# A change to a kernel

A Trainium2 kernel in Tile. Each change is traced through the code before it is run; then its result is given, and at the end why.

## The inputs

From the reference program:

~~~python
kernel_name = 'mk_adj_preln_d2_adj_512_4bbcff'
def setup_inputs(seed: int = 0):
    np.random.seed(seed)
    _w = jnp.asarray
    def _rec_inputs():
        import jax
        import jax.numpy as jnp
        _gk = jax.random.key(seed)
        x = -0.0003929 + 0.9999 * jax.random.normal(jax.random.fold_in(_gk, 1), (128, 128, 512), jnp.float32)
        _w = (1.0 + jnp.arange(128, dtype=jnp.float32)) ** -0.5
        _w = _w / _w.mean()
        _pij = jnp.clip(0.0625 * _w[:, None] * _w[None, :], 0.0, 1.0)
        _a = jax.random.uniform(jax.random.fold_in(_gk, 2), (128, 128)) < _pij
        _a = jnp.logical_or(_a, jnp.eye(128, dtype=bool))
        _af = _a.astype(jnp.float32)
        _af = _af * jax.random.uniform(jax.random.fold_in(_gk, 3), (128, 128), jnp.float32, 0.05, 1)
        adj = _af
        return x, adj
    x, adj = _rec_inputs()
    def _L0_gnn_setup():
        import jax, jax.numpy as jnp
        import numpy as np
        B, N, D, O = (8, 4096, 512, 512)
        key = jax.random.key(seed)
        k1, k2, k3, k4 = jax.random.split(key, 4)
        x = jax.random.normal(k1, (B, N, D), dtype=jnp.float32)
        adj = jax.random.uniform(k2, (N, N), dtype=jnp.float32)
        weight = jax.random.normal(k3, (D, O), dtype=jnp.float32) * 0.02
        bias = jax.random.normal(k4, (O,), dtype=jnp.float32) * 0.02
        return {'x': x, 'adj': adj, 'weight': weight, 'bias': bias}
    _L0_gnn_all = _L0_gnn_setup()
    _L0_gnn_in = {k: v for k, v in _L0_gnn_all.items() if k in ('weight', 'bias', )}
    del _L0_gnn_all
    def _L1_gnn_setup():
        import jax, jax.numpy as jnp
        import numpy as np
        B, N, D, H = (16, 1025, 512, 8)
        LN_EPS = 1e-05
        def _make_mask(key, n):
            n_proto = n - 1
            adj = jax.random.bernoulli(key, 0.03, (n_proto, n_proto)).astype(jnp.float32)
            adj = jnp.clip(adj + adj.T + jnp.eye(n_proto, dtype=jnp.float32), 0.0, 1.0)
            mask = jnp.zeros((n, n), dtype=jnp.float32)
            mask = mask.at[0, :].set(1.0).at[:, 0].set(1.0)
            mask = mask.at[1:, 1:].set(adj)
            return mask
        key = jax.random.key(seed)
        ks = jax.random.split(key, 7)
        s = 1.0 / np.sqrt(D)
        return {'x': jax.random.normal(ks[0], (B, N, D), dtype=jnp.float32), 'w_qkv': jax.random.uniform(ks[1], (D, 3 * D), dtype=jnp.float32, minval=-s, maxval=s), 'w_proj': jax.random.uniform(ks[2], (D, D), dtype=jnp.float32, minval=-s, maxval=s), 'b_proj': jnp.zeros((D,), dtype=jnp.float32), 'ln_gamma': jnp.ones((D,), dtype=jnp.float32), 'ln_beta': jnp.zeros((D,), dtype=jnp.float32), 'attn_mask': _make_mask(ks[3], N)}
    _L1_gnn_all = _L1_gnn_setup()
    _L1_gnn_in = {k: v for k, v in _L1_gnn_all.items() if k in ('w_qkv', 'w_proj', 'b_proj', 'ln_gamma', 'ln_beta', )}
    del _L1_gnn_all
    return {
        "x": x,
        "adj": adj,
        "L0_gnn_weight": _L0_gnn_in["weight"],
        "L0_gnn_bias": _L0_gnn_in["bias"],
        "L1_gnn_w_qkv": _L1_gnn_in["w_qkv"],
        "L1_gnn_w_proj": _L1_gnn_in["w_proj"],
        "L1_gnn_b_proj": _L1_gnn_in["b_proj"],
        "L1_gnn_ln_gamma": _L1_gnn_in["ln_gamma"],
        "L1_gnn_ln_beta": _L1_gnn_in["ln_beta"],
    }
~~~

## The kernel

This version passes the check below.

~~~python
import heapq
from contextlib import ExitStack
import concourse.bass as bass
import concourse.tile as tile
from concourse import mybir
from concourse.masks import make_identity
from concourse._compat import with_exitstack
F32 = mybir.dt.float32
AF = mybir.ActivationFunctionType
ALU = mybir.AluOpType
AX = mybir.AxisListType
P = 128
EPS = 1e-5
MASKED = 1e30
@with_exitstack
def kernel_body(
    ctx: ExitStack,
    tc: tile.TileContext,
    x: bass.AP,
    adj: bass.AP,
    w0: bass.AP,
    b0: bass.AP,
    w_qkv: bass.AP,
    w_proj: bass.AP,
    b_proj: bass.AP,
    gamma: bass.AP,
    beta: bass.AP,
    out: bass.AP,
):
    nc = tc.nc
    B, N, D = x.shape
    H = 8
    HD = D // H
    C = D // P
    G = 4
    Q, R = 4, 32
    F = D // 2
    assert N == P and HD * 2 == P and B % G == 0
    scale = HD ** -0.5
    const = ctx.enter_context(tc.tile_pool(name="const", bufs=1))
    work = ctx.enter_context(tc.tile_pool(name="work", bufs=2))
    stat = ctx.enter_context(tc.tile_pool(name="stat", bufs=8))
    dram = ctx.enter_context(tc.tile_pool(name="dram", bufs=3, space=bass.MemoryType.DRAM))
    psum = ctx.enter_context(tc.tile_pool(name="psum", bufs=1, space=bass.MemoryType.PSUM))
    ctx.enter_context(tc.manual_schedule())
    X, H0, YT, X1, X1D, H1, H1T, WQ, QKT, V, S, PT, OT, O, X1B, LEFT0, LEFT1, LEFT2 = ({} for _ in range(18))
    def load(i):
        X[i] = work.tile([P, D], F32, name="x", bufs=6)
        nc.sync.dma_start(out=X[i], in_=x[i])
    for i in range(2):
        load(i)
    adj_sb = const.tile([P, P], F32)
    nc.sync.dma_start(out=adj_sb, in_=adj)
    w0_sb = const.tile([P, 7, 2, F], F32)
    wp_sb = const.tile([P, 7, 2, F], F32)
    b0_b = const.tile([P, D], F32)
    bp_b = const.tile([P, D], F32)
    gamma_b = const.tile([P, D], F32)
    beta_b = const.tile([P, D], F32)
    def block(w, row, col):
        return w[row * F:(row + 1) * F, col:col + F].rearrange("(c p) o -> p c o", p=P)
    def load_square(w_sb, w):
        for k, row, col in ((0, 0, 0), (4, 0, F), (5, 1, 0), (3, 1, F)):
            nc.sync.dma_start(out=w_sb[:, k], in_=block(w, row, col))
    def broadcast(t, src):
        nc.sync.dma_start(out=t, in_=src.partition_broadcast(P))
    def combine(eng, b11, b12, b21, b22, t1, t2, t3, t4):
        eng.tensor_tensor(t1, b12, b11, op=ALU.subtract)
        eng.tensor_tensor(t2, b22, t1, op=ALU.subtract)
        eng.tensor_tensor(t3, b22, b12, op=ALU.subtract)
        eng.tensor_tensor(t4, b21, t2, op=ALU.subtract)
    def combine_square(eng, w):
        combine(eng, w[:, 0], w[:, 4], w[:, 5], w[:, 3], w[:, 1], w[:, 2], w[:, 4], w[:, 6])
    load_square(w0_sb, w0)
    for i in range(2, 4):
        load(i)
    broadcast(b0_b, b0)
    KINDS = range(3)
    def qkv_block(kind, row, col):
        return block(w_qkv, row, 2 * D + col * F if kind == 2 else col * D + kind * F)
    SUMS = {(kind, k): dram.tile([P, 2, F], F32, name=f"wt{kind}{k}", bufs=1) for kind in KINDS for k in (1, 2, 4, 6)}
    def combine_qkv(t, kind):
        bs, ts = ([work.tile([P, 2, 2, F], F32, name=n, bufs=1) for n in names] for names in (("sx", "pT"), ("s", "e")))
        bs, ts = ([t_[:, n] for t_ in ts_ for n in range(2)] for ts_ in (bs, ts))
        for n, b in enumerate(bs):
            nc.sync.dma_start(out=b, in_=qkv_block(kind, n // 2, n % 2))
        def sums():
            combine(nc.vector, *bs, *ts)
            for k, t_ in zip((1, 2, 4, 6), ts):
                nc.sync.dma_start(out=SUMS[kind, k], in_=t_)
        put(t, sums)
    def fetch(g, kind, k):
        t = WQ[g, kind, k] = work.tile([P, 2, F], F32, name="wq", bufs=5)
        plain = {0: (0, 0), 3: (1, 1), 5: (1, 0)}
        nc.sync.dma_start(out=t, in_=qkv_block(kind, *plain[k]) if k in plain else SUMS[kind, k])
    ident = const.tile([P, P], F32)
    make_identity(nc, ident)
    minus_half = const.tile([P, 1], F32)
    nc.vector.memset(minus_half, -0.5)
    adjT = const.tile([P, P], F32)
    maskb = const.tile([P, P], F32)
    def turn_adj():
        pa = psum.tile([P, P], F32, tag="at", name="pa", bufs=2)
        nc.tensor.transpose(pa, adj_sb, ident)
        nc.scalar.copy(adjT, pa)
    def make_mask():
        edge = const.tile([P, P], F32)
        some = const.tile([P, 1], F32)
        nc.vector.tensor_scalar(edge, adj_sb, 0.0, None, op0=ALU.not_equal)
        nc.vector.tensor_reduce(some, edge, AX.X, ALU.max)
        nc.vector.reciprocal(some, some)
        nc.vector.tensor_scalar(some, some, 0.0, None, op0=ALU.mult)
        nc.vector.tensor_scalar(edge, edge, 1.0, MASKED, op0=ALU.subtract, op1=ALU.mult)
        nc.vector.tensor_scalar(maskb, edge, some, None, op0=ALU.add)
    def stats_of(src):
        st = stat.tile([P, nc.vector.BN_STATS_DIM], F32, name="st")
        nc.vector.bn_stats(st, src)
        mv = stat.tile([P, nc.vector.BN_AGGR_DIM], F32, name="mv")
        nc.vector.bn_aggr(mv, st)
        ve = stat.tile([P, 1], F32, name="ve")
        nc.vector.tensor_scalar(ve, mv[:, 1:2], EPS, None, op0=ALU.add)
        rs = stat.tile([P, 1], F32, name="rs")
        nc.gpsimd.tensor_tensor(rs, ve, minus_half, op=ALU.pow)
        return mv[:, 0:1], rs
    def relu_norm(dst, src, mean, rs):
        shift = stat.tile([P, 1], F32, name="shift")
        nc.vector.tensor_scalar(shift, mean, rs, -1.0, op0=ALU.mult, op1=ALU.mult)
        nc.scalar.activation(dst, src, AF.Relu, bias=shift, scale=rs)
    def exchange(t, dst, src):
        w = src.shape[2]
        d = dram.tile([P, Q, w], F32, name=f"d{w}")
        nc.sync.dma_start(out=d, in_=src)
        put(t + 3, exchange_back, dst, d)
    def exchange_back(dst, d):
        for q in range(Q):
            nc.sync.dma_start(out=dst[q * R:(q + 1) * R, :, :],
                              in_=d[:, q, :].rearrange("(n r) w -> r n w", n=Q))
    def left_factors(t, gap, a11, a12, a21, a22, name):
        s1, s2, s3, s4 = (work.tile(list(a11.shape), F32, name=f"{name}{k}", bufs=1) for k in range(4))
        def combine(k, *a):
            put(t + k * gap, lambda: nc.gpsimd.tensor_tensor(*a[:3], op=a[3]))
        combine(0, s1, a21, a22, ALU.add)
        combine(1, s2, s1, a11, ALU.subtract)
        combine(2, s4, a12, s2, ALU.subtract)
        combine(3, s3, a11, a21, ALU.subtract)
        return a11, s1, s2, s4, s3, a12, a22
    PLAN = (("x", "start", 0), ("y", "start", 3), ("x", "start", 1), ("y", "add", 1), ("x", "add", 3),
            ("z", "add", 0), ("x", "start", 2))
    def seven(tags, product, start, results, after):
        banks = {}
        for k, (b, how, n) in enumerate(PLAN):
            t = yield
            first = k in (0, 1, 5)
            if first:
                banks[b] = psum.tile([P, 2, F], F32, tag=tags[b], name=f"p{tags[b]}", bufs=2 if b == "z" else 1)
            product(k, banks[b], first, k in (3, 5, 6))
            if how == "start":
                put(t + after, start, n, banks[b])
            else:
                put(t + after, add, results[n], banks[b])
    def add(c, p):
        nc.vector.tensor_tensor(c, p.rearrange("p a f -> p (a f)")[:, :c.shape[1]] if len(c.shape) == 2 else p, c,
                                op=ALU.add)
    def norm0(i, t):
        x_ = X[i]
        h0 = H0[i] = work.tile([P, D], F32, name="h0", bufs=2)
        mv, rs = stats_of(x_)
        put(t + 3.5, relu_norm, h0, x_, mv, rs)
        put(t + 5, lambda: nc.gpsimd.tensor_tensor(x_, x_, b0_b, op=ALU.add))
    def mix(i, t):
        p = psum.tile([P, C, P], F32, tag="at", name="pmix", bufs=2)
        for c in range(C):
            nc.tensor.matmul(p[:, c, :], lhsT=H0[i][:, c * P:(c + 1) * P], rhs=adjT, start=True, stop=True)
        del H0[i]
        if i % 2 == 0:
            YT[i // 2] = work.tile([P, C, 2, P], F32, name="yT")
        put(t + 1, nc.scalar.copy, YT[i // 2][:, :, i % 2, :], p)
    def pair_left(j, t, src, left, name):
        y = src.pop(j)
        left[j] = left_factors(t, 1.7, y[:, 0:2, 0, :], y[:, 2:4, 0, :], y[:, 0:2, 1, :], y[:, 2:4, 1, :], name)
    def pair_chain(left, w_sb, tiles, addend):
        def product(k, p, first, last):
            for c in range(2):
                nc.tensor.matmul(p[:, 0, :], lhsT=left[k][:, c, :], rhs=w_sb[:, k, c, :], start=first and c == 0,
                                 stop=last and c == 1, skip_group_check=True)
        results = [t[:, n * F:(n + 1) * F] for t in tiles for n in range(2)]
        def start(n, p):
            nc.vector.tensor_tensor(results[n], p[:, 0, :], addend[n // 2][:, n % 2 * F:(n % 2 + 1) * F], op=ALU.add)
        return seven({"x": "d0", "y": "d1", "z": "z"}, product, start, results, 1.0)
    def layer0(j):
        for b in (2 * j, 2 * j + 1):
            X1[b] = work.tile([P, D], F32, name="x1", bufs=3)
        return pair_chain(LEFT0.pop(j), w0_sb, (X1[2 * j], X1[2 * j + 1]), (X.pop(2 * j), X.pop(2 * j + 1)))
    def norm1(i, t):
        put(t + 3.5, norm1_out, i, t + 3.5, *stats_of(X1[i]))
    def norm1_out(i, t, mean, rs):
        h1 = work.tile([P, Q, C, R], F32, name="h1")
        relu_norm(h1.rearrange("p q c r -> p c q r"), X1[i].rearrange("p (c q r) -> p c q r", c=C, q=Q),
                  mean, rs)
        H1[i] = work.tile([P, Q, C * R], F32, name="h1x")
        exchange(t + 1.5, H1[i], h1.rearrange("p q c r -> p q (c r)"))
        nc.gpsimd.tensor_tensor(X1[i], X1[i], beta_b, op=ALU.add)
        X1D[i] = dram.tile([P, D], F32, name="x1d", bufs=16)
        nc.sync.dma_start(out=X1D[i], in_=X1.pop(i))
    def flip(i):
        g, j = divmod(i, G)
        if j == 0:
            H1T[g] = work.tile([P, C, G, P], F32, name="h1T")
        nc.vector.transpose(H1T[g][:, :, j, :].rearrange("p c (q r) -> p q c r", q=Q),
                            H1.pop(i).rearrange("p q (c r) -> p q c r", c=C))
    def group_left(g, t):
        h = H1T.pop(g)
        LEFT1[g] = left_factors(t, 2.8, h[:, 0:2, 0:2, :], h[:, 2:4, 0:2, :], h[:, 0:2, 2:4, :], h[:, 2:4, 2:4, :], "hsum")
    def qkv(g, kind):
        if kind == 0:
            QKT[g] = [work.tile([P, 2 * C, 2, P], F32, name="qkT", bufs=3) for _ in range(2)]
        if kind == 2:
            V[g] = [work.tile([P, 2, D], F32, name="v", bufs=3) for _ in range(2)]
            results = [t[:, :, n * F:(n + 1) * F] for t in V[g] for n in range(2)]
        else:
            results = [t[:, n * C + 2 * kind:n * C + 2 * kind + 2].rearrange("p m b n -> p m (b n)")
                       for t in QKT[g] for n in range(2)]
        def product(k, p, first, last):
            left, w = LEFT1[g][k], WQ.pop((g, kind, k))
            for half in range(2):
                for c in range(2):
                    if kind == 2:
                        lhsT, rhs = left[:, c, half, :], w[:, c, :]
                    else:
                        lhsT, rhs = w[:, c, half * P:(half + 1) * P], left[:, c].rearrange("p b n -> p (b n)")
                    nc.tensor.matmul(p[:, half, :], lhsT=lhsT, rhs=rhs, start=first and half == 0 and c == 0,
                                     stop=last and c == 1, skip_group_check=True)
        def start(n, p):
            nc.scalar.copy(results[n], p)
        odd = (3 * g + kind) % 2
        return seven({"x": f"c{odd}", "y": f"c{1 - odd}", "z": "z"}, product, start, results, 1.9)
    def scores(i, t):
        g, j = divmod(i, G)
        qk = QKT[g][j // 2]
        ps = [psum.tile([P, C, P], F32, tag="at", name=f"ps{e}", bufs=2) for e in range(2)]
        for c in range(C):
            for e in range(2):
                r = slice(e * HD, (e + 1) * HD)
                nc.tensor.matmul(ps[e][:, c, :], lhsT=qk[r, c, j % 2, :], rhs=qk[r, C + c, j % 2, :],
                                 start=True, stop=True)
        put(t + 1.2, softmax_mask, i, t + 1.2, ps)
    def softmax_mask(i, t, ps):
        s = work.tile([P, 2 * C, P], F32, name="s", bufs=1)
        m4 = maskb.unsqueeze(1).to_broadcast([P, C, P])
        for e in range(2):
            nc.vector.tensor_tensor(s[:, e * C:(e + 1) * C, :], ps[e], m4, op=ALU.add)
        mx = stat.tile([P, H], F32, name="mx")
        nc.vector.tensor_reduce(mx, s, AX.X, ALU.max)
        nc.vector.tensor_scalar(mx, mx, -scale, None, op0=ALU.mult)
        put(t + 3, softmax_exp, i, t + 3, s, mx)
    def softmax_exp(i, t, s, shift):
        e = work.tile([P, Q, H, R], F32, name="e", bufs=1)
        sm = stat.tile([P, H], F32, name="sm")
        def exps(heads):
            for h in heads:
                nc.scalar.activation(e[:, :, h, :], s[:, h, :].rearrange("p (q r) -> p q r", q=Q), AF.Exp,
                                     bias=shift[:, h:h + 1], scale=scale, accum_out=sm[:, h:h + 1])
        exps(range(H // 2))
        put(t + 2, exps, range(H // 2, H))
        put(t + 4.2, softmax_divide, i, t + 4.2, e, sm)
    def softmax_divide(i, t, e, sm):
        nc.vector.reciprocal(sm, sm)
        nc.gpsimd.tensor_tensor(e, e, sm.unsqueeze(1).unsqueeze(3).to_broadcast([P, Q, H, R]), op=ALU.mult)
        S[i] = work.tile([P, Q, H * R], F32, name="sx", bufs=1)
        exchange(t + 2, S[i], e.rearrange("p q h r -> p q (h r)"))
    def flip_probs(i):
        PT[i] = work.tile([P, 2 * C, P], F32, name="pT", bufs=1)
        nc.vector.transpose(PT[i].rearrange("p h (q r) -> p q h r", q=Q),
                            S.pop(i).rearrange("p q (h r) -> p q h r", h=H))
    def attend(i, t):
        v = V[i // G][i % G // 2][:, i % 2, :]
        p = psum.tile([P, C, P], F32, tag="at", name="po", bufs=2)
        for c in range(C):
            for e in range(2):
                h = (2 * c + e) * HD
                nc.tensor.matmul(p[e * HD:(e + 1) * HD, c, :], lhsT=v[:, h:h + HD],
                                 rhs=PT[i][:, e * C + c, :], start=True, stop=True)
        del PT[i]
        if i % 2 == 0:
            OT[i // 2] = work.tile([P, C, 2, P], F32, name="oT")
        put(t + 1.2, nc.scalar.copy, OT[i // 2][:, :, i % 2, :], p)
    def project(j):
        for b in (2 * j, 2 * j + 1):
            O[b] = work.tile([P, D], F32, name="o", bufs=3)
        return pair_chain(LEFT2.pop(j), wp_sb, (O[2 * j], O[2 * j + 1]), (bp_b, bp_b))
    def reload(i):
        X1B[i] = work.tile([P, D], F32, name="x1b", bufs=2)
        nc.sync.dma_start(out=X1B[i], in_=X1D.pop(i))
    def finish(i, t):
        o = O.pop(i)
        mean, rs = stats_of(o)
        t_ = work.tile([P, D], F32, name="t", bufs=2)
        nc.vector.scalar_tensor_tensor(t_, o, mean, gamma_b, op0=ALU.subtract, op1=ALU.mult)
        nc.gpsimd.tensor_tensor(o, o, X1B.pop(i), op=ALU.add)
        put(t + 6, finish_out, i, t_, rs, o)
    def finish_out(i, t_, rs, o):
        nc.vector.scalar_tensor_tensor(t_, t_, rs, o, op0=ALU.mult, op1=ALU.add)
        nc.sync.dma_start(out=out[i], in_=t_)
    SLOT, FILL, DRAIN = 18.2, 7.0, 10.0
    BEGIN, END = -3, B - 3
    later, count = [], [0]
    def put(t, f, *a):
        count[0] += 1
        heapq.heappush(later, (t, count[0], f, a))
    def when(i, part):
        n = SLOT if BEGIN <= i < END else FILL if i < BEGIN else DRAIN
        s = (i * SLOT if BEGIN <= i <= END else BEGIN * SLOT + (i - BEGIN) * FILL if i < BEGIN
             else END * SLOT + (i - END) * DRAIN)
        return s + part * n
    def at(i, part, f, n, top=B, timed=True):
        if 0 <= n < top:
            t = when(i, part)
            put(t, f, n, *((t,) if timed else ()))
    def run(make, times):
        c = []
        def step(t, k):
            if k == 0:
                c.append(make())
                next(c[0])
            try:
                c[0].send(t)
            except StopIteration:
                pass
        for k, t in enumerate(times):
            put(t, step, t, k)
    PAIR = (0.155, 0.30, 0.40, 0.54, 0.685, 0.79, 0.935)
    for i in range(-11, B + 4):
        at(i, 0.0, load, i + 13, timed=False)
        at(i, 0.0, scores, i)
        at(i, 0.35, mix, i + 10)
        at(i, 0.45, flip_probs, i - 1, timed=False)
        at(i, 0.52, norm0, i + 11)
        at(i, 0.735, attend, i - 1)
        if i % 2 == 0:
            j = (i + 8) // 2
            if 0 <= j < B // 2:
                put(when(i - 1, 0.35) + 2, pair_left, j, when(i - 1, 0.35) + 2, YT, LEFT0, "ysum")
                run(lambda j=j: layer0(j), [when(i, p) for p in PAIR])
                at(i, 0.97, norm1, 2 * j)
                at(i + 1, 0.3, norm1, 2 * j + 1)
            for b in (i + 6, i + 7):
                at(i, 0.57 + 0.05 * (b % 2), flip, b, timed=False)
        else:
            j = (i - 3) // 2
            if 0 <= j < B // 2:
                put(when(i - 1, 0.735) + 2, pair_left, j, when(i - 1, 0.735) + 2, OT, LEFT2, "osum")
                run(lambda j=j: project(j), [when(i, p) for p in PAIR])
                at(i, 0.5, reload, 2 * j, timed=False)
                at(i, 0.8, reload, 2 * j + 1, timed=False)
                at(i, 0.97, finish, 2 * j)
                at(i + 1, 0.3, finish, 2 * j + 1)
    steps = []
    for g in range(B // G):
        i = g * G - 3
        put(when(i - 1, 0.72), group_left, g, when(i - 1, 0.72))
        times = [when(i + n, p) for n in range(G) for p in (0.06, 0.205, 0.445, 0.59, 0.84) + ((0.97,) if n == 3 else ())]
        for kind in KINDS:
            run(lambda g=g, kind=kind: qkv(g, kind), times[7 * kind:7 * kind + 7])
        steps += [(t, g, n // 7, n % 7) for n, t in enumerate(times)]
    for n, (t, *a) in enumerate(steps):
        put(steps[n - 4][0] + 0.1 if n >= 4 else t - 10, fetch, *a)
    put(when(-10, 0.3), combine_square, nc.vector, w0_sb)
    put(when(-10, 0.2), turn_adj)
    put(when(-8, 0.9), make_mask)
    for kind, t in enumerate((when(-9, 0.2), when(-4, 0.0), when(-2, 0.1))):
        put(t, combine_qkv, t + 7, kind)
    put(when(-6, 0.5), load_square, wp_sb, w_proj)
    for t, src in ((beta_b, beta), (bp_b, b_proj), (gamma_b, gamma)):
        put(when(-8, 0.5), broadcast, t, src)
    put(when(-1, 0.5), combine_square, nc.gpsimd, wp_sb)
    while later:
        t, _, f, a = heapq.heappop(later)
        f(*a)
_INS = ["x", "adj", "L0_gnn_weight", "L0_gnn_bias", "L1_gnn_w_qkv", "L1_gnn_w_proj", "L1_gnn_b_proj",
        "L1_gnn_ln_gamma", "L1_gnn_ln_beta"]
_OUTS = [((128, 128, 512), "float32")]
def kernel(**inputs):
    import numpy as _np
    import concourse.bacc as _bacc
    import concourse.tile as _tile
    from concourse import mybir as _mybir
    from concourse.bass_utils import run_bass_kernel_spmd as _run
    nc = _bacc.Bacc("TRN2", target_bir_lowering=False, num_devices=1)
    arrays, args = {}, []
    for name in _INS:
        a = _np.ascontiguousarray(inputs[name])
        arrays[f"in_{name}_dram"] = a
        args.append(nc.dram_tensor(f"in_{name}_dram", a.shape, _mybir.dt.from_np(a.dtype), kind="ExternalInput").ap())
    for i, (shape, dtype) in enumerate(_OUTS):
        dt = _mybir.dt.from_np(_np.dtype(dtype))
        args.append(nc.dram_tensor(f"out_{i}_dram", shape, dt, kind="ExternalOutput").ap())
    with _tile.TileContext(nc) as tc:
        kernel_body(tc, *args)
    r = _run(nc, [arrays], core_ids=[0])
    got = tuple(r.results[0][f"out_{i}_dram"] for i in range(len(_OUTS)))
    return got[0]
~~~

## The check

Each version is built for the chip and then run in the instruction-level simulator with its race detector on. The run must end, and the outputs must be finite and agree with the reference within bounds. A version can fail by a data race, a semaphore race, a deadlock, NaN or inf, wrong values, a read of memory that it has not written, or a refusal by the build. The simulator fills memory that was never written with NaN and refuses most reads of bytes that still belong to an earlier tile. Tile gives a tile its slot at its first write; tiles of one tag take their slots in the order in which the code first writes them, while other ready work may be reordered; a deadlock over slots is found when the kernel is built.

## Change 1, to the kernel above

~~~diff
--- before.py
+++ after.py
@@ -80,7 +80,8 @@
         return block(w_qkv, row, 2 * D + col * F if kind == 2 else col * D + kind * F)
     SUMS = {(kind, k): dram.tile([P, 2, F], F32, name=f"wt{kind}{k}", bufs=1) for kind in KINDS for k in (1, 2, 4, 6)}
     def combine_qkv(t, kind):
-        bs, ts = ([work.tile([P, 2, 2, F], F32, name=n, bufs=1) for n in names] for names in (("sx", "pT"), ("s", "e")))
+        bs, ts = ([work.tile([P, 2, 2, F], F32, name=n, bufs=bufs) for n, bufs in names]
+                  for names in ((("sx", 1), ("pT", 2)), (("s", 2), ("e", 1))))
         bs, ts = ([t_[:, n] for t_ in ts_ for n in range(2)] for ts_ in (bs, ts))
         for n, b in enumerate(bs):
             nc.sync.dma_start(out=b, in_=qkv_block(kind, n // 2, n % 2))
@@ -95,12 +96,12 @@
         nc.sync.dma_start(out=t, in_=qkv_block(kind, *plain[k]) if k in plain else SUMS[kind, k])
     ident = const.tile([P, P], F32)
     make_identity(nc, ident)
-    minus_half = const.tile([P, 1], F32)
+    minus_half = const.tile([P, 2], F32)
     nc.vector.memset(minus_half, -0.5)
     adjT = const.tile([P, P], F32)
     maskb = const.tile([P, P], F32)
     def turn_adj():
-        pa = psum.tile([P, P], F32, tag="at", name="pa", bufs=2)
+        pa = psum.tile([P, P], F32, tag="at", name="pa", bufs=4)
         nc.tensor.transpose(pa, adj_sb, ident)
         nc.scalar.copy(adjT, pa)
     def make_mask():
@@ -112,25 +113,25 @@
         nc.vector.tensor_scalar(some, some, 0.0, None, op0=ALU.mult)
         nc.vector.tensor_scalar(edge, edge, 1.0, MASKED, op0=ALU.subtract, op1=ALU.mult)
         nc.vector.tensor_scalar(maskb, edge, some, None, op0=ALU.add)
-    def stats_of(src):
-        st = stat.tile([P, nc.vector.BN_STATS_DIM], F32, name="st")
-        nc.vector.bn_stats(st, src)
-        mv = stat.tile([P, nc.vector.BN_AGGR_DIM], F32, name="mv")
-        nc.vector.bn_aggr(mv, st)
-        ve = stat.tile([P, 1], F32, name="ve")
-        nc.vector.tensor_scalar(ve, mv[:, 1:2], EPS, None, op0=ALU.add)
-        rs = stat.tile([P, 1], F32, name="rs")
+    def stats_of(pair):
+        mv = stat.tile([P, 2, nc.vector.BN_AGGR_DIM], F32, name="mv")
+        for n, src in enumerate(pair):
+            st = stat.tile([P, nc.vector.BN_STATS_DIM], F32, name="st")
+            nc.vector.bn_stats(st, src)
+            nc.vector.bn_aggr(mv[:, n], st)
+        ve = stat.tile([P, 2], F32, name="ve")
+        nc.vector.tensor_scalar(ve, mv[:, :, 1], EPS, None, op0=ALU.add)
+        rs = stat.tile([P, 2], F32, name="rs")
         nc.gpsimd.tensor_tensor(rs, ve, minus_half, op=ALU.pow)
-        return mv[:, 0:1], rs
-    def relu_norm(dst, src, mean, rs):
-        shift = stat.tile([P, 1], F32, name="shift")
-        nc.vector.tensor_scalar(shift, mean, rs, -1.0, op0=ALU.mult, op1=ALU.mult)
-        nc.scalar.activation(dst, src, AF.Relu, bias=shift, scale=rs)
+        shift = stat.tile([P, 2], F32, name="shift")
+        def shifts():
+            nc.vector.scalar_tensor_tensor(shift, mv[:, :, 0], -1.0, rs, op0=ALU.mult, op1=ALU.mult)
+        return shifts, [dict(bias=shift[:, n:n + 1], scale=rs[:, n:n + 1]) for n in range(2)]
     def exchange(t, dst, src):
         w = src.shape[2]
         d = dram.tile([P, Q, w], F32, name=f"d{w}")
         nc.sync.dma_start(out=d, in_=src)
-        put(t + 3, exchange_back, dst, d)
+        put(t, exchange_back, dst, d)
     def exchange_back(dst, d):
         for q in range(Q):
             nc.sync.dma_start(out=dst[q * R:(q + 1) * R, :, :],
@@ -152,33 +153,40 @@
             t = yield
             first = k in (0, 1, 5)
             if first:
-                banks[b] = psum.tile([P, 2, F], F32, tag=tags[b], name=f"p{tags[b]}", bufs=2 if b == "z" else 1)
+                banks[b] = psum.tile([P, 2, F], F32, tag=tags[b], name="pz" if b == "z" else f"p{tags[b]}",
+                                      bufs=4 if b == "z" else 1)
             product(k, banks[b], first, k in (3, 5, 6))
             if how == "start":
-                put(t + after, start, n, banks[b])
+                put(t + after[k], start, n, banks[b])
             else:
-                put(t + after, add, results[n], banks[b])
+                put(t + after[k], add, results[n], banks[b])
     def add(c, p):
         nc.vector.tensor_tensor(c, p.rearrange("p a f -> p (a f)")[:, :c.shape[1]] if len(c.shape) == 2 else p, c,
                                 op=ALU.add)
-    def norm0(i, t):
-        x_ = X[i]
-        h0 = H0[i] = work.tile([P, D], F32, name="h0", bufs=2)
-        mv, rs = stats_of(x_)
-        put(t + 3.5, relu_norm, h0, x_, mv, rs)
-        put(t + 5, lambda: nc.gpsimd.tensor_tensor(x_, x_, b0_b, op=ALU.add))
+    def norm0(j, t):
+        pair = 2 * j, 2 * j + 1
+        shifts, args = stats_of([X[i] for i in pair])
+        put(t + 3, shifts)
+        def relu(i, arg):
+            h0 = H0[i] = work.tile([P, D], F32, name="h0", bufs=2)
+            nc.scalar.activation(h0, X[i], AF.Relu, **arg)
+        def bias(x_):
+            nc.gpsimd.tensor_tensor(x_, x_, b0_b, op=ALU.add)
+        for i, arg in zip(pair, args):
+            put(h0_at(i), relu, i, arg)
+            put(h0_at(i) + 2, bias, X[i])
     def mix(i, t):
-        p = psum.tile([P, C, P], F32, tag="at", name="pmix", bufs=2)
+        p = psum.tile([P, C, P], F32, tag="at", name="pmix", bufs=4)
         for c in range(C):
             nc.tensor.matmul(p[:, c, :], lhsT=H0[i][:, c * P:(c + 1) * P], rhs=adjT, start=True, stop=True)
         del H0[i]
         if i % 2 == 0:
             YT[i // 2] = work.tile([P, C, 2, P], F32, name="yT")
         put(t + 1, nc.scalar.copy, YT[i // 2][:, :, i % 2, :], p)
-    def pair_left(j, t, src, left, name):
+    def pair_left(j, t, gap, src, left, name):
         y = src.pop(j)
-        left[j] = left_factors(t, 1.7, y[:, 0:2, 0, :], y[:, 2:4, 0, :], y[:, 0:2, 1, :], y[:, 2:4, 1, :], name)
-    def pair_chain(left, w_sb, tiles, addend):
+        left[j] = left_factors(t, gap, y[:, 0:2, 0, :], y[:, 2:4, 0, :], y[:, 0:2, 1, :], y[:, 2:4, 1, :], name)
+    def pair_chain(left, w_sb, tiles, addend, x, y):
         def product(k, p, first, last):
             for c in range(2):
                 nc.tensor.matmul(p[:, 0, :], lhsT=left[k][:, c, :], rhs=w_sb[:, k, c, :], start=first and c == 0,
@@ -186,21 +194,28 @@
         results = [t[:, n * F:(n + 1) * F] for t in tiles for n in range(2)]
         def start(n, p):
             nc.vector.tensor_tensor(results[n], p[:, 0, :], addend[n // 2][:, n % 2 * F:(n % 2 + 1) * F], op=ALU.add)
-        return seven({"x": "d0", "y": "d1", "z": "z"}, product, start, results, 1.0)
+        return seven({"x": x, "y": y, "z": "at"}, product, start, results, [1.0] * 7)
     def layer0(j):
         for b in (2 * j, 2 * j + 1):
             X1[b] = work.tile([P, D], F32, name="x1", bufs=3)
-        return pair_chain(LEFT0.pop(j), w0_sb, (X1[2 * j], X1[2 * j + 1]), (X.pop(2 * j), X.pop(2 * j + 1)))
-    def norm1(i, t):
-        put(t + 3.5, norm1_out, i, t + 3.5, *stats_of(X1[i]))
-    def norm1_out(i, t, mean, rs):
+        return pair_chain(LEFT0.pop(j), w0_sb, (X1[2 * j], X1[2 * j + 1]), (X.pop(2 * j), X.pop(2 * j + 1)),
+                          "d0", "d1")
+    def norm1(j, t):
+        pair = 2 * j, 2 * j + 1
+        shifts, args = stats_of([X1[i] for i in pair])
+        put(t + 3, shifts)
+        for n, (i, arg) in enumerate(zip(pair, args)):
+            put(t + 3 + n, norm1_out, i, t + 3 + n, arg)
+    def norm1_out(i, t, arg):
         h1 = work.tile([P, Q, C, R], F32, name="h1")
-        relu_norm(h1.rearrange("p q c r -> p c q r"), X1[i].rearrange("p (c q r) -> p c q r", c=C, q=Q),
-                  mean, rs)
+        nc.scalar.activation(h1.rearrange("p q c r -> p c q r"), X1[i].rearrange("p (c q r) -> p c q r", c=C, q=Q),
+                             AF.Relu, **arg)
         H1[i] = work.tile([P, Q, C * R], F32, name="h1x")
-        exchange(t + 1.5, H1[i], h1.rearrange("p q c r -> p q (c r)"))
+        exchange(t + 4.5, H1[i], h1.rearrange("p q c r -> p q (c r)"))
+        put(t + 1.5, keep_x1, i)
+    def keep_x1(i):
         nc.gpsimd.tensor_tensor(X1[i], X1[i], beta_b, op=ALU.add)
-        X1D[i] = dram.tile([P, D], F32, name="x1d", bufs=16)
+        X1D[i] = dram.tile([P, D], F32, name="x1d", bufs=20)
         nc.sync.dma_start(out=X1D[i], in_=X1.pop(i))
     def flip(i):
         g, j = divmod(i, G)
@@ -210,7 +225,7 @@
                             H1.pop(i).rearrange("p q (c r) -> p q c r", c=C))
     def group_left(g, t):
         h = H1T.pop(g)
-        LEFT1[g] = left_factors(t, 2.8, h[:, 0:2, 0:2, :], h[:, 2:4, 0:2, :], h[:, 0:2, 2:4, :], h[:, 2:4, 2:4, :], "hsum")
+        LEFT1[g] = left_factors(t, 4, h[:, 0:2, 0:2, :], h[:, 2:4, 0:2, :], h[:, 0:2, 2:4, :], h[:, 2:4, 2:4, :], "hsum")
     def qkv(g, kind):
         if kind == 0:
             QKT[g] = [work.tile([P, 2 * C, 2, P], F32, name="qkT", bufs=3) for _ in range(2)]
@@ -233,26 +248,31 @@
         def start(n, p):
             nc.scalar.copy(results[n], p)
         odd = (3 * g + kind) % 2
-        return seven({"x": f"c{odd}", "y": f"c{1 - odd}", "z": "z"}, product, start, results, 1.9)
+        after = [1.9] * 7
+        if kind == 2:
+            after[1] = 6.2
+        return seven({"x": f"c{odd}", "y": f"c{1 - odd}", "z": "at"}, product, start, results, after)
     def scores(i, t):
         g, j = divmod(i, G)
         qk = QKT[g][j // 2]
-        ps = [psum.tile([P, C, P], F32, tag="at", name=f"ps{e}", bufs=2) for e in range(2)]
+        ps = [psum.tile([P, C, P], F32, tag="at", name=f"ps{e}", bufs=4) for e in range(2)]
         for c in range(C):
             for e in range(2):
                 r = slice(e * HD, (e + 1) * HD)
                 nc.tensor.matmul(ps[e][:, c, :], lhsT=qk[r, c, j % 2, :], rhs=qk[r, C + c, j % 2, :],
                                  start=True, stop=True)
-        put(t + 1.2, softmax_mask, i, t + 1.2, ps)
-    def softmax_mask(i, t, ps):
-        s = work.tile([P, 2 * C, P], F32, name="s", bufs=1)
+        put(t + 1, softmax_mask, i, ps)
+    def softmax_mask(i, ps):
+        s = work.tile([P, 2 * C, P], F32, name="s", bufs=2)
         m4 = maskb.unsqueeze(1).to_broadcast([P, C, P])
         for e in range(2):
             nc.vector.tensor_tensor(s[:, e * C:(e + 1) * C, :], ps[e], m4, op=ALU.add)
+        put(softmax_at(i), softmax_max, i, softmax_at(i), s)
+    def softmax_max(i, t, s):
         mx = stat.tile([P, H], F32, name="mx")
         nc.vector.tensor_reduce(mx, s, AX.X, ALU.max)
         nc.vector.tensor_scalar(mx, mx, -scale, None, op0=ALU.mult)
-        put(t + 3, softmax_exp, i, t + 3, s, mx)
+        put(t + 1.4, softmax_exp, i, t + 1.4, s, mx)
     def softmax_exp(i, t, s, shift):
         e = work.tile([P, Q, H, R], F32, name="e", bufs=1)
         sm = stat.tile([P, H], F32, name="sm")
@@ -267,14 +287,14 @@
         nc.vector.reciprocal(sm, sm)
         nc.gpsimd.tensor_tensor(e, e, sm.unsqueeze(1).unsqueeze(3).to_broadcast([P, Q, H, R]), op=ALU.mult)
         S[i] = work.tile([P, Q, H * R], F32, name="sx", bufs=1)
-        exchange(t + 2, S[i], e.rearrange("p q h r -> p q (h r)"))
+        exchange(max(t + 5, read_at(i)), S[i], e.rearrange("p q h r -> p q (h r)"))
     def flip_probs(i):
-        PT[i] = work.tile([P, 2 * C, P], F32, name="pT", bufs=1)
+        PT[i] = work.tile([P, 2 * C, P], F32, name="pT", bufs=2)
         nc.vector.transpose(PT[i].rearrange("p h (q r) -> p q h r", q=Q),
                             S.pop(i).rearrange("p q (h r) -> p q h r", h=H))
     def attend(i, t):
         v = V[i // G][i % G // 2][:, i % 2, :]
-        p = psum.tile([P, C, P], F32, tag="at", name="po", bufs=2)
+        p = psum.tile([P, C, P], F32, tag="at", name="po", bufs=4)
         for c in range(C):
             for e in range(2):
                 h = (2 * c + e) * HD
@@ -286,36 +306,36 @@
         put(t + 1.2, nc.scalar.copy, OT[i // 2][:, :, i % 2, :], p)
     def project(j):
         for b in (2 * j, 2 * j + 1):
-            O[b] = work.tile([P, D], F32, name="o", bufs=3)
-        return pair_chain(LEFT2.pop(j), wp_sb, (O[2 * j], O[2 * j + 1]), (bp_b, bp_b))
+            O[b] = work.tile([P, D], F32, name="o", bufs=4)
+        return pair_chain(LEFT2.pop(j), wp_sb, (O[2 * j], O[2 * j + 1]), (bp_b, bp_b), "d1", "d0")
     def reload(i):
         X1B[i] = work.tile([P, D], F32, name="x1b", bufs=2)
         nc.sync.dma_start(out=X1B[i], in_=X1D.pop(i))
-    def finish(i, t):
-        o = O.pop(i)
-        mean, rs = stats_of(o)
-        t_ = work.tile([P, D], F32, name="t", bufs=2)
-        nc.vector.scalar_tensor_tensor(t_, o, mean, gamma_b, op0=ALU.subtract, op1=ALU.mult)
-        nc.gpsimd.tensor_tensor(o, o, X1B.pop(i), op=ALU.add)
-        put(t + 6, finish_out, i, t_, rs, o)
-    def finish_out(i, t_, rs, o):
-        nc.vector.scalar_tensor_tensor(t_, t_, rs, o, op0=ALU.mult, op1=ALU.add)
-        nc.sync.dma_start(out=out[i], in_=t_)
-    SLOT, FILL, DRAIN = 18.2, 7.0, 10.0
-    BEGIN, END = -3, B - 3
+    def finish(j, t):
+        pair = 2 * j, 2 * j + 1
+        shifts, args = stats_of([O[i] for i in pair])
+        put(t + 3, shifts)
+        for n, (i, arg) in enumerate(zip(pair, args)):
+            put(t + 1 + 3 * n, lambda i=i: nc.gpsimd.tensor_tensor(X1B[i], X1B[i], O[i], op=ALU.add))
+            put(t + 3 + 3 * n, finish_out, i, t + 3 + 3 * n, arg)
+    def finish_out(i, t, arg):
+        n = work.tile([P, D], F32, name="t", bufs=2)
+        nc.scalar.activation(n, O.pop(i), AF.Identity, **arg)
+        put(t + 1.5, lambda: nc.gpsimd.tensor_tensor(n, n, gamma_b, op=ALU.mult))
+        put(t + 3, finish_last, i, n, X1B.pop(i))
+    def finish_last(i, n, x1):
+        nc.gpsimd.tensor_tensor(n, n, x1, op=ALU.add)
+        nc.sync.dma_start(out=out[i], in_=n)
+    SLOT, FILL = 17.8, 7.0
+    BEGIN, LAST = -3, B - G
     later, count = [], [0]
     def put(t, f, *a):
         count[0] += 1
         heapq.heappush(later, (t, count[0], f, a))
-    def when(i, part):
-        n = SLOT if BEGIN <= i < END else FILL if i < BEGIN else DRAIN
-        s = (i * SLOT if BEGIN <= i <= END else BEGIN * SLOT + (i - BEGIN) * FILL if i < BEGIN
-             else END * SLOT + (i - END) * DRAIN)
-        return s + part * n
-    def at(i, part, f, n, top=B, timed=True):
-        if 0 <= n < top:
-            t = when(i, part)
-            put(t, f, n, *((t,) if timed else ()))
+    def when(i, us):
+        if i < BEGIN:
+            return BEGIN * SLOT + (i - BEGIN + us / SLOT) * FILL
+        return i * SLOT + us
     def run(make, times):
         c = []
         def step(t, k):
@@ -328,51 +348,85 @@
                 pass
         for k, t in enumerate(times):
             put(t, step, t, k)
-    PAIR = (0.155, 0.30, 0.40, 0.54, 0.685, 0.79, 0.935)
-    for i in range(-11, B + 4):
-        at(i, 0.0, load, i + 13, timed=False)
-        at(i, 0.0, scores, i)
-        at(i, 0.35, mix, i + 10)
-        at(i, 0.45, flip_probs, i - 1, timed=False)
-        at(i, 0.52, norm0, i + 11)
-        at(i, 0.735, attend, i - 1)
-        if i % 2 == 0:
-            j = (i + 8) // 2
-            if 0 <= j < B // 2:
-                put(when(i - 1, 0.35) + 2, pair_left, j, when(i - 1, 0.35) + 2, YT, LEFT0, "ysum")
-                run(lambda j=j: layer0(j), [when(i, p) for p in PAIR])
-                at(i, 0.97, norm1, 2 * j)
-                at(i + 1, 0.3, norm1, 2 * j + 1)
-            for b in (i + 6, i + 7):
-                at(i, 0.57 + 0.05 * (b % 2), flip, b, timed=False)
+    def scores_at(i):
+        if i < LAST:
+            return when(i - i % 2, 2 + i % 2)
+        return when(LAST, 2) + (i - LAST) * 8.5
+    def softmax_at(i):
+        if i < LAST and i % 2:
+            return when(i, 0.5)
+        return scores_at(i) + 3
+    def h0_at(i):
+        return when(i - 11 - i % 2, 13.2 if i % 2 else 12)
+    def read_at(i):
+        return when(i + 1, 9) if i < LAST and i % 2 else 0
+    def flip_at(i):
+        if i < LAST:
+            return when(i + 1, 15) if i % 2 else when(i + 2, 7.4)
+        return scores_at(i) + 20.5
+    def attend_at(i):
+        if i < LAST:
+            return when(min(i - i % 2 + 4, LAST + 1), i % 2)
+        return scores_at(i) + 22
+    def stage(t, f, n, *a, bound=B):
+        if 0 <= n < bound:
+            put(t, f, n, *a)
+    PAIR = ((5.6, 8.2, 10.8, 12.5, 15.0, 15.9, 18.5), (3.2, 5.8, 8.4, 10.1, 12.7, 13.5, 16.1))
+    GROUP = (3.9, 6.5, 9.05, 13.3, 16.75), (1.5, 4.1, 6.7, 11.0, 14.4)
+    for i in range(-11, B):
+        stage(when(i, 0), load, i + 13)
+        t = when(i, (11.6, 9.2)[i % 2])
+        stage(t, mix, i + 10, t)
+        if i % 2:
+            stage(t - 4, norm0, (i + 11) // 2, t - 4, bound=B // 2)
+        if i >= 0:
+            put(scores_at(i), scores, i, scores_at(i))
+            put(flip_at(i), flip_probs, i)
+            put(attend_at(i), attend, i, attend_at(i))
+    idle = when(LAST, 13)
+    for j in range(B // 2):
+        a, b = 2 * j, 2 * j + 1
+        i = a - 8
+        t = when(i - 1, 12)
+        put(t, pair_left, j, t, 2.5, YT, LEFT0, "ysum")
+        run(lambda j=j: layer0(j), [when(i, p) for p in PAIR[0]])
+        t = when(i, PAIR[0][6]) + 1.5
+        put(t, norm1, j, t)
+        put(when(i + 2, 7.5), flip, a)
+        put(when(i + 2, 9), flip, b)
+        i = a + 5
+        t = attend_at(b) + 2
+        put(t, pair_left, j, t, 3.4 if i < LAST else 1, OT, LEFT2, "osum")
+        if i < LAST:
+            times = [when(i, p) for p in PAIR[1]]
+            end = when(i + 1, 1.2)
         else:
-            j = (i - 3) // 2
-            if 0 <= j < B // 2:
-                put(when(i - 1, 0.735) + 2, pair_left, j, when(i - 1, 0.735) + 2, OT, LEFT2, "osum")
-                run(lambda j=j: project(j), [when(i, p) for p in PAIR])
-                at(i, 0.5, reload, 2 * j, timed=False)
-                at(i, 0.8, reload, 2 * j + 1, timed=False)
-                at(i, 0.97, finish, 2 * j)
-                at(i + 1, 0.3, finish, 2 * j + 1)
+            times = [max(t, idle) + 1 + k * 1.4 for k in range(7)]
+            idle = times[6] + 1
+            end = times[6] + 2
+        run(lambda j=j: project(j), times)
+        put(end - 7, reload, a)
+        put(end - 4, reload, b)
+        put(end, finish, j, end)
     steps = []
     for g in range(B // G):
         i = g * G - 3
-        put(when(i - 1, 0.72), group_left, g, when(i - 1, 0.72))
-        times = [when(i + n, p) for n in range(G) for p in (0.06, 0.205, 0.445, 0.59, 0.84) + ((0.97,) if n == 3 else ())]
+        put(when(i - 1, 13), group_left, g, when(i - 1, 13))
+        times = sorted(when(i + n, p) for n in range(G) for p in GROUP[(i + n) % 2] + ((13.1,) if n == 0 else ()))
         for kind in KINDS:
             run(lambda g=g, kind=kind: qkv(g, kind), times[7 * kind:7 * kind + 7])
         steps += [(t, g, n // 7, n % 7) for n, t in enumerate(times)]
     for n, (t, *a) in enumerate(steps):
         put(steps[n - 4][0] + 0.1 if n >= 4 else t - 10, fetch, *a)
-    put(when(-10, 0.3), combine_square, nc.vector, w0_sb)
-    put(when(-10, 0.2), turn_adj)
-    put(when(-8, 0.9), make_mask)
-    for kind, t in enumerate((when(-9, 0.2), when(-4, 0.0), when(-2, 0.1))):
+    put(when(-10, 5), combine_square, nc.vector, w0_sb)
+    put(when(-10, 4), turn_adj)
+    put(when(-8, 16), make_mask)
+    for kind, t in enumerate((when(-9, 4), when(-4, 0), when(-2, 2))):
         put(t, combine_qkv, t + 7, kind)
-    put(when(-6, 0.5), load_square, wp_sb, w_proj)
+    put(when(-6, 9), load_square, wp_sb, w_proj)
     for t, src in ((beta_b, beta), (bp_b, b_proj), (gamma_b, gamma)):
-        put(when(-8, 0.5), broadcast, t, src)
-    put(when(-1, 0.5), combine_square, nc.gpsimd, wp_sb)
+        put(when(-8, 9), broadcast, t, src)
+    put(when(-1, 9), combine_square, nc.gpsimd, wp_sb)
     while later:
         t, _, f, a = heapq.heappop(later)
         f(*a)
~~~

### Trace

1. The hunks, in order.
- `combine_qkv`: tag `pT` goes to bufs 2 and tag `s` to bufs 2, to match later uses.
- `minus_half` becomes [P,2]. Every `at` PSUM tile takes bufs 4.
- `stats_of` works on pairs: `mv` [P,2,2], and `ve`, `rs`, `shift` [P,2], with a deferred `shifts`.
- `exchange` loses its `+3`, which moves to the callers.
- `seven`: `z` uses tag `at`, and `after` is indexed by k.
- `norm0`, `norm1` and `finish` are per pair; `keep_x1` is split off; `x1d` bufs 20.
- `project` swaps d0 and d1; `o` bufs 4. `finish` uses ScalarE Identity and GpSimd.
- The softmax is split. All timing (`when`, `scores_at`, `PAIR`, `GROUP`, tail) is new.

2. PSUM space: `at` 4 + d0 + d1 + c0 + c1 = 8 banks of 2 KiB. The Trainium skill's PSUM page gives 8 banks per partition, so it is exactly full.

3. SBUF bytes per partition.
- const: w0 and wp 28672, four broadcasts 8192, five [P,P] tiles 2560, small 64; 39488.
- work: x 12288, wq 10240, sx 4096, pT 8192, s 8192, e 4096, h0 4096, yT 8192, ysum 4096, x1 6144, h1 4096, h1x 4096, h1T 16384, hsum 8192, qkT 24576, v 12288, oT 8192, osum 4096, o 8192, x1b 4096, t 4096; 167936.
- stat: 7 tags × 8 × 32 = 1792.

The total is 209216. The Trainium skill's SBUF page leaves about 208 KiB, so about 3,600 remain.

4. Operands. `scalar_tensor_tensor(shift, mv[:, :, 0], -1.0, rs, ...)` gives -mean·rs from two SBUF inputs, both starting at partition 0. `rs` is written by GpSimd in `stats_of`, before `shifts`. GpSimd's new operands (`gamma_b`, `X1B`, `O`) are all SBUF. Identity gives (o-mean)·rs, then ·gamma, then + (x1+beta+o): the old formula. `bn_aggr(mv[:, n], st)` writes both halves before `ve` reads them.

5. Does any late `start` read a bank after the next product has accumulated into it? Bank y takes k=1 and k=3; x takes 0, 2, 4, 6. Group times from when(4g-3):
- kind 0: 1.5, 4.1, 6.7, 11, 13.1, 14.4, 21.7
- kind 1: 24.3, 26.85, 31.1, 34.55, 37.1, 39.7, 42.3
- kind 2: 46.6, 50, 57.3, 59.9, 62.45, 66.7, 70.15

Kind 2, `after[1] = 6.2`: the read is at 56.2, before k=3 at 59.9 and before the `add` to the same result at 64.35. The other reads, at +1.9, precede the next use of their bank. Bank swaps hold: kind 1 k=1 at 26.85 follows kind 0's last read at 23.6; the next group's k=1 at 75.3 follows 72.05.

6. Pair chains in the fill, scaled by 7/17.8: k1→k3 1.69, k2→k4 1.65, k4→k6 1.38, all above the read delay 1.0. Tail: 2.8. Layer0's last d0 read is at odd slot 1.7; project writes d0 at 5.8. Closed.

7. `at` occupancy. Even slot: attend at 0 and 1, freed at 1.2 and 2.2; scores at 2 (two banks) and 3 (two more), masked at 3 and 4. The peak is four. Mix and z come elsewhere. Tail from when(124): attend 17.8 and 18.8, scores 126 at 19; at most four.

8. Fill order, tight places. From when(a-9): the copy of yT is at 3.62+1=4.62, `pair_left` at 4.72. ysum: s3 at 12.22, its product k=4 at 12.9. From when(a-8): `exchange_back` for a at 16.28 against flip at 16.95, for b at 17.28 against 17.54. So H1 entries exist when popped. `h0`: relu at 12 and 13.2 follows the mix of the previous odd image at 9.2. X[a] is last read at k=2, before load a+6 at when(a-7,0).

9. Softmax, from even i. Even: max 5, exp 6.4, divide 10.6, back 15.6, flip 43.0. Odd: max 18.3, exp 19.7, divide 23.9, back 44.6, flip 50.6. The next even back is at 51.2. So `sx` with one buffer is always flipped before its next write, by 1.6 and 0.6. `e`: 19.7 follows 10.6. `pT` with two buffers: flips at 43.0 and 50.6, attends at 71.2 and 72.2, next flip 78.6. Tail: flip 123 at 15, back 124 at 15.6; flip 124 at 22.5, back 125 at 24.1; flip 125 at 31, back 126 at 32.6. Closed.

10. Long-lived tiles. `v` has three buffers: the second tile of the next group is first written at its 56.2, and the tile it replaces is last read by attend at 54.4. `qkT`: first write 77.2 against last scores 56.4. `hsum`: s1 rewritten at 66.4, last product 50.0. `osum`: tail rewrites at 20.8 to 23.8 follow project 60's k=4 at 19.6. `oT`: OT[62] written 25.2, OT[60] last read 22.4.

11. `x1b`, two buffers, in the tail (from when(124)). j=60: times 14 to 22.4, end 24.4; `finish_last` at 30.4 and 33.4. j=61: end 34.8, so reloads at 27.8 and 30.8. Here the third tile's first write is coded before the last read of the first. The same happens for j=62: reloads 38.9 and 41.9 against 40.8 and 43.8. Is that a cycle?

12. The reload at 27.8 needs GpSimd's `finish_last` for image 120. That needs the multiply (28.9) and ScalarE's `finish_out` (27.4). GpSimd work between is the divide of 126 (27.6) and the `X1B` add for 121 (28.4), whose reload was at 20.4. None needs a sync-queue DMA coded after 27.8. The `t` slot for 120 waits on an output DMA coded near 7.2. The second reload (30.8) needs 33.4, via 31.9 and 30.4, again without a later DMA. For j=62, `finish_out` at 37.8 needs the output DMA coded at 30.4, before the blocked reload. So even with each queue in code order the wait ends. It would be a build deadlock only if the builder held all engines to one order; what `manual_schedule` does there is not printed, while ready work elsewhere may be reordered.

13. `o`: four buffers; j=62 writes at 36.5, j=60 last read 30.4. `x1d`: about 14 live of 20. `keep_x1` changes X1 1.5 after the ScalarE read, and the DMA follows in code.

14. Forecast: no value or space fault was found. The riskiest access is the tail `reload` into `x1b` ahead of `finish_last`; it closes because the chain to `nc.gpsimd.tensor_tensor(n, n, x1, op=ALU.add)` depends on no later sync DMA. A slot deadlock at build is the remaining risk; a pass is expected.

Verdict before the run: it passes the check (chance of passing: 72 in 100).

### Result

The version passed the check. It also gave the right result on a Trainium2 chip.

## Why change 1 passed

A near version deadlocked:

~~~text
DeadlockException: Deadlock detected!
Tile o_22399 (needed by I-22414, InstTensorTensor from kernel.py::196) is waiting for a slot of tag 'o' (without tag= or offset=, a tile's tag is its name) of pool 'work' (bufs=3); all of that tag's slots are held by o_22255, o_22256, o_22398.
If the tiles on a line above must be live at the same time, raise bufs= for their tag or give some of them another tag.
  line 450, in kernel: with _tile.TileContext(nc) as tc:
~~~

From that version to this one:

~~~diff
--- before.py
+++ after.py
@@ -184,7 +184,7 @@
             YT[i // 2] = work.tile([P, C, 2, P], F32, name="yT")
         put(t + 1, nc.scalar.copy, YT[i // 2][:, :, i % 2, :], p)
-    def pair_left(j, t, src, left, name):
+    def pair_left(j, t, gap, src, left, name):
         y = src.pop(j)
-        left[j] = left_factors(t, 1.7, y[:, 0:2, 0, :], y[:, 2:4, 0, :], y[:, 0:2, 1, :], y[:, 2:4, 1, :], name)
+        left[j] = left_factors(t, gap, y[:, 0:2, 0, :], y[:, 2:4, 0, :], y[:, 0:2, 1, :], y[:, 2:4, 1, :], name)
     def pair_chain(left, w_sb, tiles, addend, x, y):
         def product(k, p, first, last):
@@ -226,5 +226,5 @@
     def group_left(g, t):
         h = H1T.pop(g)
-        LEFT1[g] = left_factors(t, 2.8, h[:, 0:2, 0:2, :], h[:, 2:4, 0:2, :], h[:, 0:2, 2:4, :], h[:, 2:4, 2:4, :], "hsum")
+        LEFT1[g] = left_factors(t, 4, h[:, 0:2, 0:2, :], h[:, 2:4, 0:2, :], h[:, 0:2, 2:4, :], h[:, 2:4, 2:4, :], "hsum")
     def qkv(g, kind):
         if kind == 0:
@@ -307,5 +307,5 @@
     def project(j):
         for b in (2 * j, 2 * j + 1):
-            O[b] = work.tile([P, D], F32, name="o", bufs=3)
+            O[b] = work.tile([P, D], F32, name="o", bufs=4)
         return pair_chain(LEFT2.pop(j), wp_sb, (O[2 * j], O[2 * j + 1]), (bp_b, bp_b), "d1", "d0")
     def reload(i):
@@ -389,15 +389,16 @@
         i = a - 8
         t = when(i - 1, 12)
-        put(t, pair_left, j, t, YT, LEFT0, "ysum")
+        put(t, pair_left, j, t, 2.5, YT, LEFT0, "ysum")
         run(lambda j=j: layer0(j), [when(i, p) for p in PAIR[0]])
-        put(when(i + 1, 2.2), norm1, j, when(i + 1, 2.2))
+        t = when(i, PAIR[0][6]) + 1.5
+        put(t, norm1, j, t)
         put(when(i + 2, 7.5), flip, a)
         put(when(i + 2, 9), flip, b)
         i = a + 5
         t = attend_at(b) + 2
-        put(t, pair_left, j, t, OT, LEFT2, "osum")
+        put(t, pair_left, j, t, 3.4 if i < LAST else 1, OT, LEFT2, "osum")
         if i < LAST:
             times = [when(i, p) for p in PAIR[1]]
-            end = when(i + 1, 9.5)
+            end = when(i + 1, 1.2)
         else:
             times = [max(t, idle) + 1 + k * 1.4 for k in range(7)]
~~~

The place most easily broken is tag `o` in the tail, kept right by `O[b] = work.tile([P, D], F32, name="o", bufs=4)`.

Microseconds from when(124): project 60 ends at 22.4, its finish starts at 24.4, and project 61 starts at 24.4 too. Its first tile is written at 25.4. PLAN's second step, `("y", "start", 3)`, first writes its second tile at 26.8. Pair 60 is still held: `shifts` is coded at 27.4, `finish_out` at 27.4 and 30.4. Four tiles are live.

With three slots, the VectorE add at 26.8 waits for a release that needs `finish_out`, which needs `shifts`, coded later on VectorE. If that queue keeps code order, the wait never ends. The message shows it: the second tile `o_22399`, needed by an InstTensorTensor, waits for a slot, with `o_22255`, `o_22256` and `o_22398` holding all three slots. That these are pairs 60 and 61 is likely, since the message names no images.

Of the differing lines, only bufs=4 removes this; `end = when(i + 1, 1.2)` acts only before the tail. The next pair fits: it starts writing at 36.5, after 30.4. The rule, that tiles live together need that many slots, comes from the message. The old kernel's three slots sufficed because DRAIN spacing put `finish_out` ahead of the next pair's writes.

The trace in hindsight. Steps 12 and 13 decided it. Step 13 compared pair 62's first write (36.5) with pair 60's last read (30.4), which closes the four-slot case; it did not count pair 61's second tile at 26.8 against `finish_out` at 27.4, where three slots fail. Step 12 traced the analogous wait on `x1b` and rested in part on unprinted behaviour of `manual_schedule`. The pass settles, for this version, the slot-deadlock doubt left open in steps 12 and 14.

To carry over. When a schedule change lets the next pair start before the last pair's finish, count the tiles of each tag live at each first write, and check whether the release needs an instruction coded later on the waiting engine.
